# Startup rework of the LSTM kernel: splitting of the input weights moved mostly to GpSimd, with reordered setup waits on ScalarE, TensorE and VectorE

A Trainium2 kernel in raw Bass, reviewed for correctness before it was run.

## The reference

~~~python
import numpy as np
import jax
import jax.numpy as jnp
def _softmax(x, axis=-1):
    return jax.nn.softmax(x, axis=axis)
def _gelu(x):
    return jax.nn.gelu(x, approximate=True)
def _silu(x):
    return jax.nn.silu(x)
def _sigmoid(x):
    return jax.nn.sigmoid(x)
def _layernorm(x, axis=-1, eps=1e-05):
    m = jnp.mean(x, axis=axis, keepdims=True)
    v = jnp.var(x, axis=axis, keepdims=True)
    return (x - m) / jnp.sqrt(v + eps)
def _scatter_add(tgt, idx, src, axis=0):
    return tgt.at[idx].add(src)
def _segment_sum(src, seg, n):
    return jax.ops.segment_sum(src, seg, n)
kernel_name = 'mk_cond_resid_d1_seqx_r2_bba3f0'
def setup_inputs(seed: int=0):
    np.random.seed(seed)
    _w = jnp.asarray
    def _rec_inputs():
        import jax
        import jax.numpy as jnp
        _rk = jax.random.key(seed)
        x = -0.000125 + 0.9999 * jax.random.normal(jax.random.fold_in(_rk, 1), (16, 512, 512), jnp.float32)
        _lenS = 512 - jax.random.randint(jax.random.fold_in(_rk, 7), (16,), 0, max(1, 512 // 4) + 1, jnp.int32)
        _lenS2 = 512 - jax.random.randint(jax.random.fold_in(_rk, 8), (16,), 0, max(1, 512 // 4) + 1, jnp.int32)
        cond_1024 = -0.00493535 + 1.00056 * jax.random.normal(jax.random.fold_in(_rk, 11), (16, 512), jnp.float32)
        return (x, cond_1024)
    x, cond_1024 = _rec_inputs()
    def _L0_cond_setup():
        import jax, jax.numpy as jnp
        import numpy as np
        import math
        N, T, D, H = (64, 256, 512, 512)
        key = jax.random.key(seed)
        k1, k2, k3, k4 = jax.random.split(key, 4)
        x = jax.random.normal(k1, (N, T, D), dtype=jnp.float32)
        h0 = jax.random.normal(k2, (N, H), dtype=jnp.float32)
        Wx = jax.random.normal(k3, (D, 4 * H), dtype=jnp.float32) / math.sqrt(D)
        Wh = jax.random.normal(k4, (H, 4 * H), dtype=jnp.float32) / math.sqrt(H)
        b = jnp.zeros((4 * H,), dtype=jnp.float32)
        return {'x': x, 'h0': h0, 'Wx': Wx, 'Wh': Wh, 'b': b}
    _L0_cond_all = _L0_cond_setup()
    _L0_cond_in = {k: v for k, v in _L0_cond_all.items() if k in ('Wx', 'Wh', 'b')}
    del _L0_cond_all
    return {'x': x, 'cond_1024': cond_1024, 'L0_cond_Wx': _L0_cond_in['Wx'], 'L0_cond_Wh': _L0_cond_in['Wh'], 'L0_cond_b': _L0_cond_in['b']}
def reference(x, cond_1024, L0_cond_Wx, L0_cond_Wh, L0_cond_b):
    import jax
    import jax.numpy as jnp
    def _L0_cond_ref(x, h0, Wx, Wh, b):
        import jax, jax.numpy as jnp
        import numpy as np
        import math
        N, T, D, H = (64, 256, 512, 512)
        Hdim = h0.shape[1]
        xW = jnp.einsum('ntd,dg->ntg', x, Wx) + b
        def step(carry, xw_t):
            prev_h, prev_c = carry
            a = xw_t + prev_h @ Wh
            i = jax.nn.sigmoid(a[:, :Hdim])
            f = jax.nn.sigmoid(a[:, Hdim:2 * Hdim])
            o = jax.nn.sigmoid(a[:, 2 * Hdim:3 * Hdim])
            g = jnp.tanh(a[:, 3 * Hdim:])
            next_c = f * prev_c + i * g
            next_h = o * jnp.tanh(next_c)
            return ((next_h, next_c), next_h)
        c0 = jnp.zeros_like(h0)
        _, hs = jax.lax.scan(step, (h0, c0), jnp.swapaxes(xW, 0, 1))
        return jnp.swapaxes(hs, 0, 1)
    x = x + _L0_cond_ref(x, cond_1024, L0_cond_Wx, L0_cond_Wh, L0_cond_b)
    return x
_drawn_inputs = setup_inputs
def setup_inputs(seed=0):
    import zlib
    import numpy as np
    out = dict(_drawn_inputs(seed))
    spreads = {'L0_cond_b': (0.0, 0.1)}
    factors = {}
    for name, (base, spread) in spreads.items():
        noise = np.random.default_rng([zlib.crc32(name.encode()), seed]).standard_normal(out[name].shape)
        drawn = base * np.exp(spread * noise) if base else spread * noise
        out[name] = jnp.asarray(drawn.astype(out[name].dtype))
    for name, factor in factors.items():
        out[name] = (out[name] * factor).astype(out[name].dtype)
    return out
~~~

## The kernel before

This version passed the check below.

~~~python
from contextlib import ExitStack
import concourse.bass as bass
from concourse import mybir
ALU = mybir.AluOpType
ACT = mybir.ActivationFunctionType
AX = mybir.AxisListType
F32 = mybir.dt.float32
F16 = mybir.dt.float16
BF16 = mybir.dt.bfloat16
I32 = mybir.dt.int32
TINY = 2.0 ** -60
G, Q, C, B = 4, 4, 4, 16
NG = 2
CHUNK = 16
QUARTER = 4
QUARTERS = CHUNK // QUARTER
GATE_ORDER = (3, 1, 0, 2)
def lstm_kernel(nc, x, h0, wx, wh, bias, out):
    P, T = out.shape[0], out.shape[1]
    F = C * B
    CHUNKS = T // CHUNK
    HALF = CHUNK // 2
    GL = 256
    assert P == 128 and T % CHUNK == 0 and CHUNKS >= 2 and x.shape[1] == T // 2
    with ExitStack() as ctx:
        def sb(name, shape, dt):
            return ctx.enter_context(nc.sbuf_tensor(name, shape, dt))
        def psum(name, shape, dt):
            return ctx.enter_context(nc.psum_tensor(name, shape, dt))
        def sem(name):
            return ctx.enter_context(nc.semaphore(name))
        w32 = {k: sb(f"{k}32", [128, C, NG * Q, GL], F32) for k in ("wx", "wh")}
        w_high = {k: sb(f"{k}_high", [128, C, NG * Q, GL], F16) for k in ("wx", "wh")}
        w_low = {k: sb(f"{k}_low", [128, C, NG * Q, GL], F16) for k in ("wx", "wh")}
        b_rows = sb("b_rows", [128, NG, GL], F32)
        h0_feat = sb("h0_feat", [128, C, B], F32)
        ones = sb("ones", [128, 128], F32)
        ones_16 = sb("ones_16", [128, 128], BF16)
        w_tops = sb("w_tops", [128, 2, C], F32)
        tops = sb("tops", [128, 3], F32)
        bounds = sb("bounds", [128, 3], F32)
        exponents = sb("exponents", [128, 3], I32)
        scale_bits = sb("scale_bits", [128, 3], I32)
        inverse_bits = sb("inverse_bits", [128, 3], I32)
        wx_scale, wh_scale, h0_scale = (scale_bits[:, n:n + 1].bitcast(F32) for n in range(3))
        wx_inverse, wh_inverse = (inverse_bits[:, n:n + 1].bitcast(F32) for n in range(2))
        half_scale = sb("half_scale", [128, 2], F32)
        top_scale = sb("top_scale", [128, 1], F32)
        h0_cap = sb("h0_cap", [128, 1], F32)
        factors = sb("factors", [128, 4], F32)
        x_tops = sb("x_tops", [128, 4], F32)
        x_top = sb("x_top", [128, 1], BF16)
        x_bound = sb("x_bound", [128, 1], F32)
        x_exponent = sb("x_exponent", [128, 1], I32)
        x_scale_bits = sb("x_scale_bits", [128, 1], I32)
        acc_scale = sb("acc_scale", [128, 1], F32)
        scales = [sb(f"scales{i}", [128, 4], F32) for i in range(2)]
        inverses = [sb(f"inverses{i}", [128, 4], I32) for i in range(2)]
        x_ring = [sb(f"x_ring{i}", [128, CHUNK // 2, 2 * F], F32) for i in range(2)]
        x_halves = sb("x_halves", [128, CHUNK // 2, C, 2, 2 * B], F16)
        step_mask = sb("step_mask", [128, 2], F32)
        out_ring = [sb(f"out_ring{i}", [128, HALF, F], F32) for i in range(2)]
        h_halves = [sb(f"h_halves{i}", [128, C, 3, B], F16) for i in range(2)]
        h_feat = [sb(f"h_feat{i}", [128, C, B], F32) for i in range(2)]
        turned = [sb(f"turned{n}", [128, 8, 2, B], F32) for n in range(NG)]
        o_preact = [sb(f"o_preact{n}", [128, 2, B], F32) for n in range(NG)]
        gates = [[sb(f"gates{p}{n}", [128, 5, 2 * B], F32) for n in range(NG)] for p in range(2)]
        products = [sb(f"products{n}", [128, 2, 2 * B], F32) for n in range(NG)]
        o_gate = [sb(f"o_gate{n}", [128, 2 * B], F32) for n in range(NG)]
        acc = [psum(f"acc{p}", [128, NG, 512], F32) for p in range(2)]
        x_acc = [psum(f"x_acc{i}", [128, NG, GL], F32) for i in range(2)]
        wx_sums = acc[1][:, 1, 0:4]
        wh_sums = acc[0][:, 1, 0:4]
        mailbox = [psum(f"mailbox{n}", [128, 512], F32) for n in range(NG)]
        preact = [mailbox[n][:, 0:96].rearrange("p (k b) -> p k b", b=B) for n in range(NG)]
        cell = [mailbox[n][:, 128:128 + 2 * B] for n in range(NG)]
        x_sums = mailbox[1][:, 256:257]
        cell_tanh = [mailbox[n][:, 480:480 + 2 * B] for n in range(NG)]
        w_loaded = {k: [sem(f"{k}_loaded{c}") for c in range(C)] for k in ("wx", "wh")}
        b_loaded = sem("b_loaded")
        h0_loaded = sem("h0_loaded")
        x_loaded = [sem(f"x_loaded{i}") for i in range(2)]
        out_free = [sem(f"out_free{i}") for i in range(2)]
        ones_ready = sem("ones_ready")
        zeroed = sem("zeroed")
        dve_setup = sem("dve_setup")
        tops_ready = sem("tops_ready")
        sums_ready = sem("sums_ready")
        wx_scale_ready = sem("wx_scale_ready")
        wh_scale_ready = sem("wh_scale_ready")
        wx_high_done = sem("wx_high_done")
        wh_high_done = sem("wh_high_done")
        wx_low_done = sem("wx_low_done")
        wh_low_done = sem("wh_low_done")
        b_ready = sem("b_ready")
        x_tops_done = sem("x_tops_done")
        x_top_ready = sem("x_top_ready")
        x_sum_ready = sem("x_sum_ready")
        x_scale_ready = sem("x_scale_ready")
        scale_step = sem("scale_step")
        x_high_ready = sem("x_high_ready")
        x_ready = sem("x_ready")
        acc_opened = sem("acc_opened")
        bias_placed = sem("bias_placed")
        x_summed = sem("x_summed")
        acc_filled = sem("acc_filled")
        mask_cleared = sem("mask_cleared")
        mask_ready = sem("mask_ready")
        acc_ready = sem("acc_ready")
        turned_ready = sem("turned_ready")
        preact_ready = sem("preact_ready")
        gates_ready = sem("gates_ready")
        o_preact_ready = [sem(f"o_preact_ready{n}") for n in range(NG)]
        o_ready = sem("o_ready")
        products_ready = sem("products_ready")
        cell_ready = sem("cell_ready")
        cell_kept = sem("cell_kept")
        h_parts_ready = [sem(f"h_parts_ready{n}") for n in range(NG)]
        h_high_ready = sem("h_high_ready")
        h_feat_ready = sem("h_feat_ready")
        h_ready = sem("h_ready")
        out_ready = sem("out_ready")
        block = ctx.enter_context(nc.Block())
        @block.sync
        def _(sp):
            for c in range(C):
                sp.dma_start(w32["wx"][:, c, 0:Q], wx[:, c, 0:Q]).then_inc(w_loaded["wx"][c], 16)
            sp.dma_start(x_ring[0][:], x[:, 0:CHUNK // 2, :]).then_inc(x_loaded[0], 16)
            for c in range(C):
                sp.dma_start(w32["wh"][:, c, 0:Q], wh[:, c, 0:Q]).then_inc(w_loaded["wh"][c], 16)
            sp.dma_start(x_ring[1][:], x[:, CHUNK // 2:CHUNK, :]).then_inc(x_loaded[1], 16)
            for first in range(0, T, QUARTER):
                chunk, at = divmod(first, CHUNK)
                half, slot = divmod(at, HALF)
                sp.wait_ge(out_ready, first + QUARTER)
                sp.dma_start(out[:, first:first + QUARTER, :], out_ring[half][:, slot:slot + QUARTER]).then_inc(out_free[half], 16)
                if chunk + 2 < CHUNKS:
                    ahead = first // 2 + CHUNK
                    sp.dma_start(x_ring[chunk % 2][:, at // 2:at // 2 + QUARTER // 2], x[:, ahead:ahead + QUARTER // 2, :])\
                        .then_inc(x_loaded[chunk % 2], 16)
            for half in range(2):
                sp.wait_ge(out_free[half], 32 * CHUNKS + 1)
        @block.gpsimd
        def _(pool):
            pool.memset(ones[:], 1.0).then_inc(ones_ready, 1)
            pool.memset(ones_16[:], 1.0).then_inc(ones_ready, 1)
            for p in range(2):
                pool.memset(h_halves[p][:], 0.0).then_inc(zeroed, 1)
                for n in range(NG):
                    pool.memset(gates[p][n][:], 0.0).then_inc(zeroed, 1)
            for half in range(2):
                pool.memset(out_ring[half][:], 0.0).then_inc(out_free[half], 1)
            for parity in range(2):
                pool.memset(step_mask[:, parity:parity + 1], parity).then_inc(mask_cleared, 1)
            pool.wait_ge(mask_cleared, 2)
            for j in range(Q):
                for parity in range(2):
                    pool.memset(step_mask[32 * j:32 * j + B, parity:parity + 1], 1 - parity).then_inc(mask_ready, 1)
            pool.wait_ge(mask_ready, 2 * Q)
            for half in range(2):
                pool.wait_ge(out_free[half], 1)
            for t in range(T):
                pool.wait_ge(turned_ready, NG * t + 1)
                pool.tensor_tensor(o_preact[0][:], turned[0][:, 6:8, 0, :], turned[0][:, 6:8, 1, :], ALU.add)\
                    .then_inc(o_preact_ready[0], 1)
                par = t % 2
                following = (t + 1) // CHUNK % 2
                if t + 1 < T and (t + 1) % CHUNK == 0 or t == 0:
                    pool.wait_ge(x_scale_ready, (t + 1) // CHUNK + 1)
                for n in range(NG):
                    pool.wait_ge(o_ready, NG * t + n + 1)
                    pool.tensor_scalar(o_gate[n][:], gates[par][n][:, 4, :], 1.0, scales[following][:, 1:2], ALU.add, ALU.mult)\
                        .then_inc(h_parts_ready[n], 1)
        @block.scalar
        def _(act):
            for c in range(C):
                act.dma_start(w32["wx"][:, c, Q:], wx[:, c, Q:]).then_inc(w_loaded["wx"][c], 16)
            act.dma_start(h0_feat[:], h0).then_inc(h0_loaded, 16)
            for c in range(C):
                act.dma_start(w32["wh"][:, c, Q:], wh[:, c, Q:]).then_inc(w_loaded["wh"][c], 16)
            act.dma_start(b_rows[:], bias).then_inc(b_loaded, 16)
            def high_of_w(k, n, c, done):
                act.activation(w_high[k][:, c, :, 0:64], w32[k][:, c, :, 0:64], ACT.Copy, scale=scale_bits[:, n:n + 1].bitcast(F32))
                act.activation(w_high[k][:, c, :, 64:GL], w32[k][:, c, :, 64:GL], ACT.Copy, scale=half_scale[:, n:n + 1])\
                    .then_inc(done, 1)
            act.wait_ge(wx_scale_ready, 1)
            for c in range(C):
                high_of_w("wx", 0, c, wx_high_done)
            def high_of_x(chunk, q):
                two = slice(QUARTER // 2 * q, QUARTER // 2 * (q + 1))
                act.activation(x_halves[:, two, :, 0, :], x_ring[chunk % 2][:, two, :].rearrange("p t (c b) -> p t c b", b=2 * B),
                               ACT.Copy, scale=scales[chunk % 2][:, 0:1]).then_inc(x_high_ready, 1)
            rescale = [act.alloc_register(f"rescale{p}") for p in range(2)]
            b_scale = [act.alloc_register(f"b_scale{p}") for p in range(2)]
            act.wait_ge(wh_scale_ready, 1)
            high_of_w("wh", 1, 0, wh_high_done)
            act.wait_ge(x_loaded[0], 16)
            act.wait_ge(x_scale_ready, 1)
            high_of_x(0, 0)
            high_of_w("wh", 1, 1, wh_high_done)
            high_of_x(0, 1)
            high_of_w("wh", 1, 2, wh_high_done)
            high_of_w("wh", 1, 3, wh_high_done)
            act.reg_load(rescale[0], inverses[0][0:1, 3:4])
            act.reg_load(b_scale[0], scales[0][0:1, 3:4].bitcast(I32))
            def place_bias(pair):
                act.activation(x_acc[pair % 2][:], b_rows[:], ACT.Copy, scale=b_scale[2 * pair // CHUNK % 2]).then_inc(bias_placed, 1)
            def fill(t):
                act.activation(acc[t % 2][:, :, 0:GL], x_acc[t // 2 % 2][:], ACT.Copy, scale=step_mask[:, t % 2:t % 2 + 1])\
                    .then_inc(acc_filled, 1)
            act.wait_ge(b_ready, 1)
            act.wait_ge(acc_opened, 2 * NG + 2)
            place_bias(0)
            place_bias(1)
            act.wait_ge(mask_ready, 2 * Q)
            act.wait_ge(x_summed, 1)
            fill(0)
            for t in range(T):
                par = t % 2
                chunk, at = divmod(t, CHUNK)
                if t % 2 == 1 and t + 3 < T:
                    act.wait_ge(acc_filled, t + 1)
                    place_bias((t + 3) // 2)
                if t + 1 < T:
                    if t % 2 == 1:
                        act.wait_ge(x_summed, (t + 1) // 2 + 1)
                    fill(t + 1)
                def three_gates(n):
                    act.wait_ge(preact_ready, NG * t + n + 1)
                    act.activation(gates[par][n][:, 1:4, :], preact[n].rearrange("p (g c) b -> p g (c b)", c=2), ACT.Tanh,
                                   scale=rescale[chunk % 2]).then_inc(gates_ready, 1)
                def last_gate(n):
                    act.wait_ge(o_preact_ready[n], t + 1)
                    act.activation(gates[par][n][:, 4, :], o_preact[n][:].rearrange("p c b -> p (c b)"), ACT.Tanh,
                                   scale=rescale[chunk % 2]).then_inc(o_ready, 1)
                def tanh_of_cell(n):
                    act.wait_ge(cell_ready, NG * t + n + 1)
                    act.activation(cell_tanh[n], cell[n], ACT.Tanh, scale=0.5)\
                        .then_inc(h_parts_ready[n], 1)
                three_gates(0)
                last_gate(0)
                three_gates(1)
                tanh_of_cell(0)
                last_gate(1)
                tanh_of_cell(1)
                if chunk == 0 and at in (0, 1):
                    high_of_x(chunk, at + 2)
                if at in (11, 12, 13, 14) and chunk + 1 < CHUNKS:
                    if at == 11:
                        act.wait_ge(x_scale_ready, chunk + 2)
                        act.reg_load(rescale[(chunk + 1) % 2], inverses[(chunk + 1) % 2][0:1, 3:4])
                        act.reg_load(b_scale[(chunk + 1) % 2], scales[(chunk + 1) % 2][0:1, 3:4].bitcast(I32))
                        act.wait_ge(x_loaded[(chunk + 1) % 2], 16 + 16 * QUARTERS * ((chunk + 1) // 2))
                    high_of_x(chunk + 1, at - 11)
        @block.tensor
        def _(pe):
            pe.wait_ge(ones_ready, 2)
            pe.wait_ge(tops_ready, 1)
            pe.matmul(wx_sums[:, 0:1], ones[:], tops[:, 0:1], start=True, stop=True).then_inc(sums_ready, 1)
            pe.wait_ge(x_top_ready, 1)
            pe.matmul(x_sums, ones_16[:], x_top[:], start=True, stop=True).then_inc(x_sum_ready, 1)
            pe.wait_ge(tops_ready, 2)
            pe.matmul(wh_sums[:, 1:3], ones[:], tops[:, 1:3], start=True, stop=True).then_inc(sums_ready, 1)
            def input_part(pair, of):
                for c in of:
                    for half, w in ((0, w_high["wx"]), (1, w_high["wx"]), (0, w_low["wx"])):
                        for j in range(Q):
                            last = pe.matmul(x_acc[pair % 2][32 * j:32 * j + 32], x_halves[:, pair % (CHUNK // 2), c, half],
                                             w[:, c].rearrange("p (n q) g -> p q n g", q=Q)[:, j],
                                             start=False, stop=False, skip_group_check=True)
                return last
            def recurrent_low(par, n, of):
                for c in of:
                    for j in range(Q):
                        pe.matmul(acc[par][32 * j:32 * j + 32, n, 0:GL], h_halves[1 - par][:, c, 0:2], w_low["wh"][:, c, n * Q + j],
                                  start=False, stop=False, skip_group_check=True)
            def recurrent_high(par, n, of):
                for c in of:
                    for j in range(Q):
                        last = pe.matmul(acc[par][32 * j:32 * j + 32, n, 0:GL], h_halves[1 - par][:, c, 1:3], w_high["wh"][:, c, n * Q + j],
                                         start=False, stop=c == C - 1, skip_group_check=True)
                return last
            pe.wait_ge(wx_low_done, C)
            pe.wait_ge(zeroed, 6)
            for p in range(2):
                for n in range(NG):
                    for j in range(Q):
                        opened = pe.matmul(acc[p][32 * j:32 * j + 32, n, 0:GL], h_halves[0][:, 0, 0:2], w_high["wx"][:, 0, j],
                                           start=True, stop=False, skip_group_check=True)
                    opened.then_inc(acc_opened, 1)
            for i in range(2):
                for j in range(Q):
                    opened = pe.matmul(x_acc[i][32 * j:32 * j + 32], h_halves[0][:, 0, 0:2],
                                       w_high["wx"][:, 0].rearrange("p (n q) g -> p q n g", q=Q)[:, j],
                                       start=True, stop=False, skip_group_check=True)
                opened.then_inc(acc_opened, 1)
            pe.wait_ge(x_ready, 1)
            pe.wait_ge(bias_placed, 1)
            input_part(0, (0, 1, 2, 3)).then_inc(x_summed, 1)
            pe.wait_ge(bias_placed, 2)
            input_part(1, (0, 1))
            pe.wait_ge(acc_filled, 1)
            pe.wait_ge(h_ready, NG)
            for c in range(C):
                pe.wait_ge(wh_low_done, c + 1)
                recurrent_low(0, 0, (c,))
                first = recurrent_high(0, 0, (c,))
                recurrent_low(0, 1, (c,))
                second = recurrent_high(0, 1, (c,))
                if c == C - 1:
                    first.then_inc(acc_ready, 1)
                    second.then_inc(acc_ready, 1)
            for t in range(T):
                par = t % 2
                chunk, at = divmod(t, CHUNK)
                if t > 0:
                    pe.wait_ge(h_high_ready, NG * t + 1)
                    recurrent_low(par, 0, (0, 1))
                    recurrent_low(par, 1, (0, 1))
                    pe.wait_ge(h_ready, NG * t + 1)
                    recurrent_high(par, 0, (0, 1))
                    pe.wait_ge(h_high_ready, NG * t + 2)
                    recurrent_low(par, 0, (2, 3))
                    pe.wait_ge(h_ready, NG * t + 2)
                    recurrent_high(par, 0, (2, 3)).then_inc(acc_ready, 1)
                    recurrent_high(par, 1, (0, 1))
                    recurrent_low(par, 1, (2, 3))
                    recurrent_high(par, 1, (2, 3)).then_inc(acc_ready, 1)
                if at == 6 and chunk + 1 < CHUNKS:
                    pe.wait_ge(x_top_ready, chunk + 2)
                    pe.matmul(x_sums, ones_16[:], x_top[:], start=True, stop=True).then_inc(x_sum_ready, 1)
                if t + 1 < T:
                    pair = (t + 3) // 2
                    if 2 * pair >= T:
                        pe.wait_ge(acc_filled, t + 2)
                    elif t % 2 == 1:
                        if at == 13:
                            pe.wait_ge(x_ready, QUARTERS * (chunk + 1) + 1)
                        pe.wait_ge(bias_placed, pair + 1)
                        input_part(pair, (0,))
                        pe.wait_ge(acc_filled, t + 2)
                        input_part(pair, (1,))
                    else:
                        input_part(pair, (2,))
                        pe.wait_ge(acc_filled, t + 2)
                        input_part(pair, (3,)).then_inc(x_summed, 1)
        @block.vector
        def _(dve):
            count = [0]
            def then(ins):
                count[0] += 1
                ins.then_inc(dve_setup, 1)
                dve.wait_ge(dve_setup, count[0])
            def search_w(k, n, c):
                dve.wait_ge(w_loaded[k][c], 32)
                dve.tensor_reduce(w_tops[:, n, c:c + 1], w32[k][:, c], AX.XY, ALU.max, apply_absolute_value=True)\
                    .then_inc(dve_setup, 1)
                count[0] += 1
            def scale_of(sums, a, b):
                then(dve.tensor_scalar(bounds[:, a:b], sums[:, a:b], TINY, None, ALU.max))
                then(dve.tensor_scalar(exponents[:, a:b], bounds[:, a:b].bitcast(I32), 0x7F800000, None, ALU.bitwise_and))
                dve.tensor_scalar(scale_bits[:, a:b], exponents[:, a:b], -1.0, float((127 + 14 + 127) << 23), ALU.mult, ALU.add)
                then(dve.tensor_scalar(inverse_bits[:, a:b], exponents[:, a:b], float(-(14 << 23)), None, ALU.add))
            def low_of_w(k, n, c, high_done, done):
                dve.wait_ge(high_done, c + 1)
                dve.scalar_tensor_tensor(w_low[k][:, c, :, 0:64], w32[k][:, c, :, 0:64], scale_bits[:, n:n + 1].bitcast(F32),
                                         w_high[k][:, c, :, 0:64], ALU.mult, ALU.subtract)
                dve.scalar_tensor_tensor(w_low[k][:, c, :, 64:GL], w32[k][:, c, :, 64:GL], half_scale[:, n:n + 1],
                                         w_high[k][:, c, :, 64:GL], ALU.mult, ALU.subtract).then_inc(done, 1)
            for c in range(C):
                search_w("wx", 0, c)
            dve.wait_ge(dve_setup, count[0])
            dve.tensor_reduce(tops[:, 0:1], w_tops[:, 0], AX.X, ALU.max).then_inc(tops_ready, 1)
            dve.wait_ge(x_loaded[0], 16)
            dve.tensor_reduce(x_top[:], x_ring[0][:], AX.XY, ALU.max, apply_absolute_value=True).then_inc(x_top_ready, 1)
            dve.wait_ge(sums_ready, 1)
            scale_of(wx_sums, 0, 1)
            dve.tensor_scalar(half_scale[:, 0:1], wx_scale, 0.5, None, ALU.mult).then_inc(wx_scale_ready, 1)
            dve.wait_ge(h0_loaded, 16)
            then(dve.tensor_reduce(tops[:, 2:3], h0_feat[:], AX.XY, ALU.max, apply_absolute_value=True))
            dve.wait_ge(wx_scale_ready, 1)
            for c in range(C):
                search_w("wh", 1, c)
            dve.wait_ge(dve_setup, count[0])
            dve.tensor_reduce(tops[:, 1:2], w_tops[:, 1], AX.X, ALU.max).then_inc(tops_ready, 1)
            def x_bound_of():
                dve.tensor_scalar(x_bound[:], x_sums, TINY, None, ALU.max).then_inc(scale_step, 1)
            def x_exponent_of():
                dve.tensor_scalar(x_exponent[:], x_bound[:].bitcast(I32), 0x7F800000, None, ALU.bitwise_and).then_inc(scale_step, 1)
            def x_scale_of():
                dve.tensor_scalar(x_scale_bits[:], x_exponent[:], -1.0, float((127 + 14 + 127) << 23), ALU.mult, ALU.add)\
                    .then_inc(scale_step, 1)
            def acc_scale_of():
                dve.tensor_scalar(acc_scale[:], x_scale_bits[:].bitcast(F32), wx_scale, top_scale[:], ALU.mult, ALU.min)\
                    .then_inc(scale_step, 1)
            def scales_of(par):
                dve.tensor_scalar(scales[par][:], factors[:], acc_scale[:], None, ALU.mult).then_inc(scale_step, 1)
            def inverses_of(par):
                dve.tensor_scalar(inverses[par][:], scales[par][:].bitcast(I32), -1.0, float(254 << 23), ALU.mult, ALU.add)\
                    .then_inc(x_scale_ready, 1)
            dve.wait_ge(x_sum_ready, 1)
            x_bound_of()
            dve.wait_ge(scale_step, 1)
            x_exponent_of()
            dve.wait_ge(scale_step, 2)
            x_scale_of()
            low_of_w("wx", 0, 0, wx_high_done, wx_low_done)
            dve.wait_ge(sums_ready, 2)
            scale_of(wh_sums, 1, 3)
            dve.tensor_scalar(half_scale[:, 1:2], wh_scale, 0.5, None, ALU.mult).then_inc(wh_scale_ready, 1)
            low_of_w("wx", 0, 1, wx_high_done, wx_low_done)
            dve.tensor_scalar(top_scale[:], wh_scale, 2.0 ** 13, None, ALU.mult)
            dve.tensor_scalar(h0_cap[:], wh_scale, h0_scale, None, ALU.mult)
            dve.tensor_copy(factors[:, 0:1], wx_inverse)
            dve.tensor_scalar(factors[:, 1:2], wh_inverse, 0.5, None, ALU.mult)
            dve.tensor_copy(factors[:, 2:3], wh_inverse)
            then(dve.memset(factors[:, 3:4], 1.0))
            dve.wait_ge(scale_step, 3)
            acc_scale_of()
            dve.wait_ge(scale_step, 4)
            then(dve.tensor_scalar(acc_scale[:], acc_scale[:], h0_cap[:], None, ALU.min))
            scales_of(0)
            dve.wait_ge(scale_step, 5)
            inverses_of(0)
            low_of_w("wx", 0, 2, wx_high_done, wx_low_done)
            low_of_w("wx", 0, 3, wx_high_done, wx_low_done)
            dve.wait_ge(zeroed, 6)
            dve.wait_ge(x_scale_ready, 1)
            dve.tensor_scalar(h_halves[1][:, :, 1, :], h0_feat[:], scales[0][:, 2:3], None, ALU.mult).then_inc(h_high_ready, NG)
            dve.wait_ge(h_high_ready, NG)
            dve.scalar_tensor_tensor(h_halves[1][:, :, 2, :], h0_feat[:], scales[0][:, 2:3], h_halves[1][:, :, 1, :],
                                     ALU.mult, ALU.subtract).then_inc(h_ready, NG)
            dve.wait_ge(b_loaded, 16)
            dve.tensor_scalar(b_rows[:, :, 64:GL], b_rows[:, :, 64:GL], 0.5, None, ALU.mult).then_inc(b_ready, 1)
            def low_of_x(chunk, q):
                two = slice(QUARTER // 2 * q, QUARTER // 2 * (q + 1))
                halves = x_halves[:, two].rearrange("p t c s b -> p (t c) s b")
                dve.wait_ge(x_high_ready, QUARTERS * chunk + q + 1)
                dve.scalar_tensor_tensor(halves[:, :, 1, :], x_ring[chunk % 2][:, two, :].rearrange("p t (c b) -> p (t c) b", b=2 * B),
                                         scales[chunk % 2][:, 0:1], halves[:, :, 0, :], ALU.mult, ALU.subtract).then_inc(x_ready, 1)
            low_of_x(0, 0)
            for c in range(C):
                low_of_w("wh", 1, c, wh_high_done, wh_low_done)
            low_of_x(0, 1)
            for t in range(T):
                par = t % 2
                chunk, at = divmod(t, CHUNK)
                later = (chunk + 1) % 2
                following = (t + 1) // CHUNK % 2
                nth = [NG * t + n + 1 for n in range(NG)]
                def turn(n):
                    dve.wait_ge(acc_ready, nth[n])
                    dve.transpose(turned[n][:].rearrange("p g s b -> p (g s b)"), acc[par][:, n, 0:GL]).then_inc(turned_ready, 1)
                def add_three(n):
                    dve.wait_ge(turned_ready, nth[n])
                    dve.tensor_tensor(preact[n], turned[n][:, 0:6, 0, :], turned[n][:, 0:6, 1, :], ALU.add)\
                        .then_inc(preact_ready, 1)
                def add_last(n):
                    dve.tensor_tensor(o_preact[n][:], turned[n][:, 6:8, 0, :], turned[n][:, 6:8, 1, :], ALU.add)\
                        .then_inc(o_preact_ready[n], 1)
                def gate_products(n):
                    dve.wait_ge(gates_ready, nth[n])
                    dve.scalar_tensor_tensor(products[n][:], gates[par][n][:, 2:4, :], 1.0, gates[par][n][:, 0:2, :],
                                             ALU.add, ALU.mult).then_inc(products_ready, 1)
                def new_cell(n):
                    dve.wait_ge(products_ready, nth[n])
                    dve.scalar_tensor_tensor(cell[n], products[n][:, 0, :], 0.5, products[n][:, 1, :],
                                             ALU.mult, ALU.add).then_inc(cell_ready, 1)
                def keep_cell(n):
                    dve.scalar_tensor_tensor(gates[1 - par][n][:, 0, :], products[n][:, 0, :], 0.5, products[n][:, 1, :],
                                             ALU.mult, ALU.add).then_inc(cell_kept, 1)
                def high_of_h(n):
                    og, ct = (k.rearrange("p (c b) -> p c b", b=B) for k in (o_gate[n][:], cell_tanh[n]))
                    dve.wait_ge(h_parts_ready[n], 2 * (t + 1))
                    dve.tensor_tensor(h_halves[par][:, 2 * n:2 * n + 2, 1, :], og, ct, ALU.mult).then_inc(h_high_ready, 1)
                def full_h(n):
                    og, ct = (k.rearrange("p (c b) -> p c b", b=B) for k in (o_gate[n][:], cell_tanh[n]))
                    dve.tensor_tensor(h_feat[par][:, 2 * n:2 * n + 2, :], og, ct, ALU.mult).then_inc(h_feat_ready, 1)
                def low_of_h(n):
                    cs = slice(2 * n, 2 * n + 2)
                    dve.wait_ge(h_feat_ready, nth[n])
                    dve.tensor_tensor(h_halves[par][:, cs, 2, :], h_feat[par][:, cs, :], h_halves[par][:, cs, 1, :], ALU.subtract)\
                        .then_inc(h_ready, 1)
                turn(0)
                add_three(0)
                turn(1)
                gate_products(0)
                if at == 6 and chunk + 1 < CHUNKS:
                    dve.wait_ge(x_sum_ready, chunk + 2)
                add_three(1)
                new_cell(0)
                add_last(1)
                gate_products(1)
                high_of_h(0)
                new_cell(1)
                full_h(0)
                keep_cell(0)
                low_of_h(0)
                high_of_h(1)
                full_h(1)
                keep_cell(1)
                low_of_h(1)
                dve.wait_ge(cell_kept, NG * (t + 1))
                half, slot = divmod(at, HALF)
                if slot == 0:
                    dve.wait_ge(out_free[half], 32 * chunk + 1)
                x_now = x_ring[chunk % 2][:, at // 2, :].rearrange("p (c s b) -> p c s b", s=2, b=B)[:, :, at % 2, :]
                dve.scalar_tensor_tensor(out_ring[half][:, slot, :].rearrange("p (c b) -> p c b", b=B), h_feat[par][:],
                                         inverses[following][:, 2:3].bitcast(F32), x_now, ALU.mult, ALU.add).then_inc(out_ready, 1)
                if chunk == 0 and at in (1, 2):
                    low_of_x(chunk, at + 1)
                if chunk + 1 == CHUNKS:
                    continue
                if at in (1, 2, 3, 4):
                    if at == 1:
                        dve.wait_ge(x_loaded[later], 16 + 16 * QUARTERS * ((chunk + 1) // 2))
                    q = at - 1
                    dve.tensor_reduce(x_tops[:, q:q + 1], x_ring[later][:, QUARTER // 2 * q:QUARTER // 2 * (q + 1), :], AX.XY, ALU.max,
                                      apply_absolute_value=True).then_inc(x_tops_done, 1)
                elif at == 5:
                    dve.wait_ge(x_tops_done, QUARTERS * (chunk + 1))
                    dve.tensor_reduce(x_top[:], x_tops[:], AX.X, ALU.max).then_inc(x_top_ready, 1)
                elif at == 6:
                    x_bound_of()
                elif at == 7:
                    dve.wait_ge(scale_step, 5 * chunk + 6)
                    x_exponent_of()
                    dve.wait_ge(scale_step, 5 * chunk + 7)
                    x_scale_of()
                elif at == 8:
                    dve.wait_ge(scale_step, 5 * chunk + 8)
                    acc_scale_of()
                elif at == 9:
                    dve.wait_ge(scale_step, 5 * chunk + 9)
                    scales_of(later)
                elif at == 10:
                    dve.wait_ge(scale_step, 5 * chunk + 10)
                    inverses_of(later)
                elif at in (12, 13, 14, 15):
                    low_of_x(chunk + 1, at - 12)
def kernel(**inputs):
    import numpy as np
    from concourse import bacc
    from concourse.bass_utils import run_bass_kernel_spmd
    nc = bacc.Bacc("TRN2", target_bir_lowering=False, num_devices=1)
    x = np.asarray(inputs["x"])
    T = x.shape[1]
    def features_first(a):
        return a.reshape(B, -1, Q, C, 32).transpose(2, 4, 1, 3, 0).reshape(128, -1, C * B)
    def weight_tiles(w):
        w = w.reshape(Q, C, 32, G, Q, NG, 2, 32)[:, :, :, GATE_ORDER]
        return w.transpose(0, 2, 1, 5, 4, 3, 6, 7).reshape(128, C, NG * Q, 256)
    def bias_rows(b):
        rows = b.reshape(G, Q, NG, 2, 32)[list(GATE_ORDER)].transpose(1, 2, 0, 3, 4).reshape(Q, 1, NG, 256)
        return rows.repeat(2 * B, axis=1).reshape(128, NG, 256)
    laid = {
        "x": features_first(x).reshape(128, T // 2, 2, C, B).transpose(0, 1, 3, 2, 4).reshape(128, T // 2, 2 * C * B),
        "h0": features_first(np.asarray(inputs["cond_1024"])[:, None]).reshape(128, C, B),
        "wx": weight_tiles(np.asarray(inputs["L0_cond_Wx"])),
        "wh": weight_tiles(np.asarray(inputs["L0_cond_Wh"])),
        "b": bias_rows(np.asarray(inputs["L0_cond_b"])),
    }
    arrays, args = {}, []
    for name, a in laid.items():
        a = np.ascontiguousarray(a)
        arrays[f"in_{name}"] = a
        args.append(nc.dram_tensor(f"in_{name}", a.shape, mybir.dt.from_np(a.dtype), kind="ExternalInput").ap())
    args.append(nc.dram_tensor("out_0", (128, T, C * B), F32, kind="ExternalOutput").ap())
    lstm_kernel(nc, *args)
    r = run_bass_kernel_spmd(nc, [arrays], core_ids=[0])
    y = np.asarray(r.results[0]["out_0"])
    return np.ascontiguousarray(y.reshape(Q, 32, T, C, B).transpose(4, 2, 0, 3, 1).reshape(B, T, Q * C * 32))
~~~

## The change

The change shortens the kernel's startup, where VectorE used to form the low fp16 half of every `wx` tile. GpSimd now forms the low halves of tiles 0 to 2 by scaling `w32["wx"]` in place and subtracting the high half, while VectorE keeps tile 3. ScalarE halves the bias and places it earlier. TensorE opens its PSUM accumulators once the first high tile exists and consumes each `wx` tile as its low half arrives, on one semaphore per tile.

~~~diff
--- before.py
+++ after.py
@@ -89,9 +89,10 @@
         wx_scale_ready = sem("wx_scale_ready")
         wh_scale_ready = sem("wh_scale_ready")
         wx_high_done = sem("wx_high_done")
         wh_high_done = sem("wh_high_done")
-        wx_low_done = sem("wx_low_done")
+        wx_scaled = sem("wx_scaled")
+        wx_low_done = [sem(f"wx_low_done{c}") for c in range(C)]
         wh_low_done = sem("wh_low_done")
         b_ready = sem("b_ready")
         x_tops_done = sem("x_tops_done")
         x_top_ready = sem("x_top_ready")
@@ -158,8 +159,17 @@
                     pool.memset(step_mask[32 * j:32 * j + B, parity:parity + 1], 1 - parity).then_inc(mask_ready, 1)
             pool.wait_ge(mask_ready, 2 * Q)
             for half in range(2):
                 pool.wait_ge(out_free[half], 1)
+            pool.wait_ge(wx_scale_ready, 1)
+            for c in range(C - 1):
+                pool.wait_ge(wx_high_done, c + 1)
+                for cols, scale in ((slice(0, 64), wx_scale), (slice(64, GL), half_scale[:, 0:1])):
+                    pool.tensor_scalar(w32["wx"][:, c, :, cols], w32["wx"][:, c, :, cols], scale, None, ALU.mult)\
+                        .then_inc(wx_scaled, 1)
+                pool.wait_ge(wx_scaled, 2 * (c + 1))
+                pool.tensor_tensor(w_low["wx"][:, c], w32["wx"][:, c], w_high["wx"][:, c], ALU.subtract)\
+                    .then_inc(wx_low_done[c], 1)
             for t in range(T):
                 pool.wait_ge(turned_ready, NG * t + 1)
                 pool.tensor_tensor(o_preact[0][:], turned[0][:, 6:8, 0, :], turned[0][:, 6:8, 1, :], ALU.add)\
                     .then_inc(o_preact_ready[0], 1)
@@ -191,27 +201,29 @@
                 act.activation(x_halves[:, two, :, 0, :], x_ring[chunk % 2][:, two, :].rearrange("p t (c b) -> p t c b", b=2 * B),
                                ACT.Copy, scale=scales[chunk % 2][:, 0:1]).then_inc(x_high_ready, 1)
             rescale = [act.alloc_register(f"rescale{p}") for p in range(2)]
             b_scale = [act.alloc_register(f"b_scale{p}") for p in range(2)]
+            def place_bias(pair):
+                act.activation(x_acc[pair % 2][:], b_rows[:], ACT.Copy, scale=b_scale[2 * pair // CHUNK % 2]).then_inc(bias_placed, 1)
+            def fill(t):
+                act.activation(acc[t % 2][:, :, 0:GL], x_acc[t // 2 % 2][:], ACT.Copy, scale=step_mask[:, t % 2:t % 2 + 1])\
+                    .then_inc(acc_filled, 1)
+            act.wait_ge(b_loaded, 16)
+            act.activation(b_rows[:, :, 64:GL], b_rows[:, :, 64:GL], ACT.Copy, scale=0.5).then_inc(b_ready, 1)
             act.wait_ge(wh_scale_ready, 1)
             high_of_w("wh", 1, 0, wh_high_done)
             act.wait_ge(x_loaded[0], 16)
             act.wait_ge(x_scale_ready, 1)
             high_of_x(0, 0)
-            high_of_w("wh", 1, 1, wh_high_done)
-            high_of_x(0, 1)
-            high_of_w("wh", 1, 2, wh_high_done)
-            high_of_w("wh", 1, 3, wh_high_done)
             act.reg_load(rescale[0], inverses[0][0:1, 3:4])
             act.reg_load(b_scale[0], scales[0][0:1, 3:4].bitcast(I32))
-            def place_bias(pair):
-                act.activation(x_acc[pair % 2][:], b_rows[:], ACT.Copy, scale=b_scale[2 * pair // CHUNK % 2]).then_inc(bias_placed, 1)
-            def fill(t):
-                act.activation(acc[t % 2][:, :, 0:GL], x_acc[t // 2 % 2][:], ACT.Copy, scale=step_mask[:, t % 2:t % 2 + 1])\
-                    .then_inc(acc_filled, 1)
             act.wait_ge(b_ready, 1)
             act.wait_ge(acc_opened, 2 * NG + 2)
             place_bias(0)
+            high_of_w("wh", 1, 1, wh_high_done)
+            high_of_w("wh", 1, 2, wh_high_done)
+            high_of_w("wh", 1, 3, wh_high_done)
+            high_of_x(0, 1)
             place_bias(1)
             act.wait_ge(mask_ready, 2 * Q)
             act.wait_ge(x_summed, 1)
             fill(0)
@@ -279,9 +291,9 @@
                     for j in range(Q):
                         last = pe.matmul(acc[par][32 * j:32 * j + 32, n, 0:GL], h_halves[1 - par][:, c, 1:3], w_high["wh"][:, c, n * Q + j],
                                          start=False, stop=c == C - 1, skip_group_check=True)
                 return last
-            pe.wait_ge(wx_low_done, C)
+            pe.wait_ge(wx_high_done, 1)
             pe.wait_ge(zeroed, 6)
             for p in range(2):
                 for n in range(NG):
                     for j in range(Q):
@@ -295,9 +307,13 @@
                                        start=True, stop=False, skip_group_check=True)
                 opened.then_inc(acc_opened, 1)
             pe.wait_ge(x_ready, 1)
             pe.wait_ge(bias_placed, 1)
-            input_part(0, (0, 1, 2, 3)).then_inc(x_summed, 1)
+            for c in (0, 1, 3, 2):
+                pe.wait_ge(wx_high_done, c + 1)
+                pe.wait_ge(wx_low_done[c], 1)
+                summed = input_part(0, (c,))
+            summed.then_inc(x_summed, 1)
             pe.wait_ge(bias_placed, 2)
             input_part(1, (0, 1))
             pe.wait_ge(acc_filled, 1)
             pe.wait_ge(h_ready, NG)
@@ -403,13 +419,11 @@
             dve.wait_ge(scale_step, 1)
             x_exponent_of()
             dve.wait_ge(scale_step, 2)
             x_scale_of()
-            low_of_w("wx", 0, 0, wx_high_done, wx_low_done)
             dve.wait_ge(sums_ready, 2)
             scale_of(wh_sums, 1, 3)
             dve.tensor_scalar(half_scale[:, 1:2], wh_scale, 0.5, None, ALU.mult).then_inc(wh_scale_ready, 1)
-            low_of_w("wx", 0, 1, wx_high_done, wx_low_done)
             dve.tensor_scalar(top_scale[:], wh_scale, 2.0 ** 13, None, ALU.mult)
             dve.tensor_scalar(h0_cap[:], wh_scale, h0_scale, None, ALU.mult)
             dve.tensor_copy(factors[:, 0:1], wx_inverse)
             dve.tensor_scalar(factors[:, 1:2], wh_inverse, 0.5, None, ALU.mult)
@@ -421,18 +435,15 @@
             then(dve.tensor_scalar(acc_scale[:], acc_scale[:], h0_cap[:], None, ALU.min))
             scales_of(0)
             dve.wait_ge(scale_step, 5)
             inverses_of(0)
-            low_of_w("wx", 0, 2, wx_high_done, wx_low_done)
-            low_of_w("wx", 0, 3, wx_high_done, wx_low_done)
+            low_of_w("wx", 0, 3, wx_high_done, wx_low_done[3])
             dve.wait_ge(zeroed, 6)
             dve.wait_ge(x_scale_ready, 1)
             dve.tensor_scalar(h_halves[1][:, :, 1, :], h0_feat[:], scales[0][:, 2:3], None, ALU.mult).then_inc(h_high_ready, NG)
             dve.wait_ge(h_high_ready, NG)
             dve.scalar_tensor_tensor(h_halves[1][:, :, 2, :], h0_feat[:], scales[0][:, 2:3], h_halves[1][:, :, 1, :],
                                      ALU.mult, ALU.subtract).then_inc(h_ready, NG)
-            dve.wait_ge(b_loaded, 16)
-            dve.tensor_scalar(b_rows[:, :, 64:GL], b_rows[:, :, 64:GL], 0.5, None, ALU.mult).then_inc(b_ready, 1)
             def low_of_x(chunk, q):
                 two = slice(QUARTER // 2 * q, QUARTER // 2 * (q + 1))
                 halves = x_halves[:, two].rearrange("p t c s b -> p (t c) s b")
                 dve.wait_ge(x_high_ready, QUARTERS * chunk + q + 1)
~~~

## The check

The check is the build for the chip, then a run in the instruction-level simulator with its race detector on. The run must end, and the outputs must be finite and agree with the reference within bounds. The ways it can end:

A. it passes
B. a data race: two accesses to the same memory (SBUF, PSUM or DRAM) that nothing orders, a PSUM bank conflict among them
C. a semaphore race: a wait that different increments can meet, or an increment or clear that is not ordered with a wait and can change what the wait sees
D. deadlock or hang: instructions wait on each other for ever, whether the build finds the cycle, the simulator stops, or the run times out
E. NaN or inf turns up in an output or on the way
F. wrong values: finite, but they differ from the reference by more than the check allows
G. a read of memory that was never written or still holds another tile's data, or an access out of bounds
H. the build refuses the kernel: no space, an operand or instruction that the hardware rules do not allow, or a check of the builder such as low-precision accumulation
I. the chip stops the program with an error

## The review, before the run

**PSUM opening, the riskiest place.** The small sums of the scale search live inside the accumulators: `wx_sums = acc[1][:, 1, 0:4]` and `wh_sums = acc[0][:, 1, 0:4]`. TensorE later opens all of `acc[p][..., n, 0:GL]` with `start=True` matmuls on zero stationary data, which overwrites those columns.

The old `pe.wait_ge(wx_low_done, C)` stood before the opening. VectorE issued its last increment in `low_of_w("wx", 0, 3, ...)`, after `scale_of(wh_sums, 1, 3)`. That wait therefore also protected VectorE's read of the sums. The new wait is `pe.wait_ge(wx_high_done, 1)`.

- `wx_sums`: VectorE reads it in `scale_of(wx_sums, 0, 1)`, then increments `wx_scale_ready`. ScalarE waits for that, writes tile 0 and increments `wx_high_done`. The read is ordered before the opening of `acc[1]`.
- `wh_sums`: TensorE writes it after `tops_ready` reaches 2, increments `sums_ready`, and goes straight to the opening. `wx_high_done >= 1` depends only on `wx_scale_ready`, which VectorE raised before it searched `wh`. `zeroed >= 6` comes from GpSimd's first memsets. Neither follows VectorE's read of `sums[:, 1:3]`.

So the second group of opening matmuls (p=0, n=1, columns 0 to 255) and VectorE's `bounds` read of columns 1 and 2 in the same bank have no order. `sums_ready` orders the first write before the read, but nothing returns from VectorE to TensorE.

The gap in time is small too. After `tops_ready` 2, VectorE runs `x_bound_of`, `x_exponent_of` and `x_scale_of` with semaphore waits before it reads `wh_sums`. TensorE has only the sum matmul and four n=0 matmuls before the overwrite. If the overwrite wins, the bound becomes `TINY` = 2^-60, the scale becomes 2^74, and the fp16 weights overflow. The PSUM page of the Trainium skill also says that TensorE and VectorE on one bank and quadrant at once is a collision.

**In-place scaling on GpSimd.** For tiles 0 to 2 the earlier readers of `w32["wx"][:, c]` are VectorE's `search_w`, finished before `wx_scale_ready`, and ScalarE's `high_of_w`, finished at `wx_high_done >= c + 1`. VectorE now reads only tile 3, which GpSimd never touches. The two column slices are disjoint. Safe.

**GpSimd read after write.** Two increments per tile match `pool.wait_ge(wx_scaled, 2 * (c + 1))`: 2, 4, 6. Safe.

**Counts.** `wx_low_done[0..2]` get one increment each from GpSimd and `wx_low_done[3]` one from VectorE. One semaphore per tile avoids two engines feeding one wait. `wx_high_done` reaches 4 from ScalarE alone. `acc_opened` still reaches 6. `bias_placed`, `x_ready` and `h_ready` are unchanged.

**Deadlock.** ScalarE's `place_bias(0)` needs the opening, which of the high and low `wx` tiles needs only high tile 0. TensorE's first input part needs `x_ready` 1, which needs `high_of_x(0, 0)`, placed before the bias. Tile 2 arrives from GpSimd before its main loop. No cycle.

**x and bias.** Pairs 0 and 1 both lie in quarter 0, so moving `high_of_x(0, 1)` later is harmless. ScalarE waits on `b_loaded`, halves `b_rows` in place, and waits on `b_ready` before reading it. Safe.

**Numerics.** Scales are powers of two, so the scaled fp32 product and the subtraction match the old fused operation. Summing tiles in order 0, 1, 3, 2 changes only rounding.

**Build.** GpSimd touches only SBUF here. Its `tensor_scalar` with a pointer scalar is already used; the mixed fp32/fp16 subtract is a small unknown.

Least trusted: `pe.wait_ge(wx_high_done, 1)` before the opening of `acc[0][:, 1]`. TensorE needs a wait there on something VectorE raises after reading `wh_sums`, such as `wh_scale_ready`.

A 4%, B 88%, C 1%, D 1%, E 2%, F 2%, G 0.5%, H 1%, I 0.5%

Forecast: B.

## The result

The version failed with a data race.

~~~text
PsumBankConflict: PSUM bank conflict (core 0): DVE READ(acc0) and the earlier PE WRITE(acc0) both use PSUM bank 1, partitions 0-31, and nothing orders them: the earlier instruction is PE instruction #8 and engine DVE is only synchronized with PE instructions through #3. Two engines may not access one 2048-byte PSUM bank within the same 32-partition quadrant at the same time, reads included and whether or not their bytes overlap (here partitions 0-31 on PE and 0-127 on DVE): the bank is one single-ported RAM per partition and the hardware does not arbitrate. On trn2 the NEFF runs to completion and NRT reports TRAINIUM_NC_ERROR_TYPE_PSUM_COLLISION (NRT_EXEC_COMPLETED_WITH_ERR, code 1004), a colliding read can return corrupted data and a colliding Activation or DVE write is mostly dropped; measured for every pairing of a PE write, an Activation read or write and a DVE read or write in one block, clean across quadrants and across banks. Order the two with a semaphore wait, or put them on different banks. (neuron-cc's scheduler fences such pairs, in a pass concourse does not run; Tile serializes the accesses to each PSUM bank.)
Prior Instruction I-11314 :  PE Matmult out=[dt.float32@acc0_set+512:[[1024, 32], [1, 256]]] in=[dt.float16@wx_high_set:[[8192, 128], [1, 256]], dt.float16@h_halves0_set:[[192, 128], [1, 32]]] start_tensor_calc=True stop_tensor_calc=False tile_size=(128, 32) tile_position=(0, 0) 
Current Instruction I-59353 : DVE TensorScalarPtr wait:S[sums_ready]>=2 out=[dt.float32@bounds_set+1:[[3, 128], [1, 2]]] in=[dt.float32@acc0_set+513:[[1024, 128], [1, 2]], 0.0000000000000000008673617379884035] op0=AluOpType.max reverse0=False op1=AluOpType.bypass reverse1=False apply_transpose=False is_tensor_scalar_addr=False is_scalar_tensor_tensor=False is_tensor_tensor_scan=False negate_second_output=False  update:S[dve_setup]++1
~~~

## The repair

A later version passed the same check. Against the failing version:

~~~diff
--- before.py
+++ after.py
@@ -70,11 +70,11 @@
         acc = [psum(f"acc{p}", [128, NG, 512], F32) for p in range(2)]
         x_acc = [psum(f"x_acc{i}", [128, NG, GL], F32) for i in range(2)]
         wx_sums = acc[1][:, 1, 0:4]
-        wh_sums = acc[0][:, 1, 0:4]
         mailbox = [psum(f"mailbox{n}", [128, 512], F32) for n in range(NG)]
         preact = [mailbox[n][:, 0:96].rearrange("p (k b) -> p k b", b=B) for n in range(NG)]
         cell = [mailbox[n][:, 128:128 + 2 * B] for n in range(NG)]
         x_sums = mailbox[1][:, 256:257]
+        wh_sums = mailbox[0][:, 256:260]
         cell_tanh = [mailbox[n][:, 480:480 + 2 * B] for n in range(NG)]
         w_loaded = {k: [sem(f"{k}_loaded{c}") for c in range(C)] for k in ("wx", "wh")}
         b_loaded = sem("b_loaded")
~~~

## Which parts matter

Each of these was run through the same check:

- only the part of the repair at lines 78 to 78 (from `cell_tanh = [mailbox[n][:, 480:480 + 2 * B] for n in range(NG)]`) of the failing version: passed the check

## Why

**The fault.** Before the change, the scratch columns for the `wh` scale search were taken from an accumulator: `wh_sums = acc[0][:, 1, 0:4]`. TensorE writes columns 1 and 2 of it with `pe.matmul(wh_sums[:, 1:3], ones[:], tops[:, 1:3], ...)` and increments `sums_ready`. VectorE reads them in `scale_of(wh_sums, 1, 3)` after `dve.wait_ge(sums_ready, 2)`. TensorE later overwrites the same columns when it opens `acc[p][32 * j:32 * j + 32, n, 0:GL]` with `start=True`.

The sharing is legal only if the opening comes after VectorE's read. The old `pe.wait_ge(wx_low_done, C)` gave that order without saying so. It needed all four `low_of_w("wx", ...)` increments, and VectorE issued three of them after `scale_of(wh_sums, 1, 3)`.

The change replaced this wait with `pe.wait_ge(wx_high_done, 1)`. ScalarE raises that semaphore once `wx_scale_ready` is up, and VectorE raises `wx_scale_ready` before it even searches `wh`. The other wait, `pe.wait_ge(zeroed, 6)`, follows only GpSimd's memsets. No semaphore leads from VectorE's read back to TensorE before the opening.

**The message.** Counting TensorE's matmuls gives its numbers:
- #1 is `wx_sums`, #2 is `x_sums` and #3 is `wh_sums`.
- #4 to #7 open p=0, n=0 for j=0 to 3.
- #8 opens p=0, n=1, j=0.

#8 is the reported write: offset 512 is n=1, and partitions 0-31 are j=0. `sums_ready >= 2` synchronises VectorE with TensorE only through #3, as the message says. The read at offset 513, two columns wide into `bounds_set+1`, is the `TINY` clamp on `sums[:, 1:3]`. It lies in the bank of n=1 and comes after #8 in the simulated order. The same gap holds for j=1 to 3, which the message does not list.

**The repair.** The line that matters is `wh_sums = mailbox[0][:, 256:260]`, inserted before `cell_tanh`. Applied alone it passed. The old binding then still stood, but the later assignment replaced it before any engine block used the name. Deleting the old line is therefore tidying.

This is a cure. `mailbox[0]` is one bank of its own, and its columns 256 to 259 are used by nothing else. TensorE writes that bank only in matmul #3. The next access after VectorE's read is VectorE's own write of `preact[0]`, and ScalarE reads that only after `preact_ready`. The opening no longer touches the bytes or the bank of VectorE's `wh_sums` read, so TensorE may open early as the change wants.

`wx_sums` could stay in `acc[1]`. VectorE reads it before raising `wx_scale_ready`, and the new wait on `wx_high_done` follows that.

Keeping the old place and adding `pe.wait_ge(wh_scale_ready, 1)` before the opening would also order the pair (not run).

**Not settled.** The run stopped at the conflict, so no output of the failing version was seen. By the code, an opening that lands first leaves zeros, since `h_halves[0]` is zeroed. The bound would become 2^-60 and the scale 2^74, too large for the fp16 weights (not run).

## On a chip

It could do harm on a chip: the PSUM page of the Trainium skill reports that a TensorE write overlapping a VectorE read in one bank and quadrant raises a collision error, ends with status 1004 and mostly returns wrong data to the reader. Even without overlap in time, the code lets the opening matmul replace the sums with zeros before VectorE reads them. How the two would fall in time on a chip is not shown.

## The review in hindsight

The review was right in letter and in place. The deciding step was to ask what else the removed wait had ordered: "That wait therefore also protected VectorE's read of the sums." It then followed the new wait to its source and found that "`wx_high_done >= 1` depends only on `wx_scale_ready`, which VectorE raised before it searched `wh`."

It treated the two scratch areas separately, which kept `wx_sums` out of suspicion; the repaired version leaves that one in `acc[1]` and passes. Its count of "the sum matmul and four n=0 matmuls" before the overwrite agrees with the tool's instructions #3 and #8.

Its proposed remedy, a wait such as `wh_scale_ready`, differs from the repair that was run, which moved the buffer; the wait itself was not run.

## What to carry to other kernels

When a wait is weakened or replaced, list every access the old wait ordered, not only the data it was named for; scratch that borrows an accumulator's columns is easy to overlook. Follow the new semaphore back to its producer and check that each earlier reader and writer of the memory about to be written comes before it. In PSUM, make that check by bank and 32-partition quadrant, and where a borrowed buffer blocks an earlier start, moving it to a bank that the early writer never touches can remove the dependency; check the order of the new bank's other accesses in the same way.
